# A change to a kernel

A Trainium2 kernel in raw Bass. Each change is traced through the code before it is run; then its result is given, and at the end why.

## The inputs

From the reference program:

~~~python
kernel_name = 'mk_flamingo_gated_d1_seqx_r4_7100e9'
~~~

The reference program's inputs, by name, type and shape:

~~~text
x: float32 [32, 112, 256]
ctx_1024: float32 [32, 375, 256]
g_xattn: float32 [1]
g_ffn: float32 [1]
L0_xattn_wq: float32 [256, 256]
L0_xattn_bq: float32 [256]
L0_xattn_wk: float32 [256, 256]
L0_xattn_bk: float32 [256]
L0_xattn_wv: float32 [256, 256]
L0_xattn_bv: float32 [256]
L0_xattn_wo: float32 [256, 256]
L0_xattn_bo: float32 [256]
L0_ffn_router_w: float32 [256, 8]
L0_ffn_w1: float32 [256, 1024]
L0_ffn_b1: float32 [1024]
L0_ffn_w2: float32 [1024, 256]
L0_ffn_b2: float32 [256]
~~~

## The kernel

This version passes the check below. Parts that the changes do not touch are left out, as marked.

~~~python
from contextlib import ExitStack
import concourse.bass as bass
from concourse import mybir
F32 = mybir.dt.float32
F32R = mybir.dt.float32r
ALU = mybir.AluOpType
ACT = mybir.ActivationFunctionType
AX = mybir.AxisListType
NB, SQ, D = 32, 112, 256
SK = 375
SKP = SK + 1
NH, DH = 16, 16
NPAIR = NH // 2
FF, NE = 1024, 8
GB = 2
NG = NB // GB
TOK = GB * SQ
DC = D // 128
FC = FF // 128
KC, KN = 3, SK // 3
SCALE = float(DH) ** -0.5
EPS = 1e-5
LAG = 4
RING = 4
VW = DH + 1
HR = 3
W2_PART = 2
def stages(text):
    out, head = [], 0
    for word in text.split():
        name, _, i = word.partition(".")
        if name == "s":
            i, head = head, head + 1
        out.append((name, int(i or 0)))
    return out
ORDER = [stages(text) for text in (
    """m ks kl cl qs xl ct mt s k.0 x2t s k.1 l1 s n1 up.0 s up.1 lo.0 n2 up.2 lo.1 s up.3 lo.2 up.4 lo.3 s
       up.5 lo.4 up.6 lo.5 s up.7 lo.6 xn s rt lo.7 st.0 s rx xt st.1 v.0 st.2 s st.3 q.0 st.4 s q.1 st.5 s
       st.6 wo st.7 s st.8 s v.1 st.9 s st.10 s st.11 v.2 pv.0 pv.1 pv.2 pv.3 au""",
    """m ql ks kl cl ol ct mt s k.0 n1 s k.1 rw.0 s n2 rw.1 v.0 rw.2 s v.1 s rw.3 wo s st.0 rw.4 s st.1 rw.5
       dh.0 rw.6 st.2 s rw.7 st.3 s dn.0 st.4 s st.5 s dh.1 st.6 s st.7 dn.1 st.8 s st.9 s s st.10 s st.11
       v.2 pv.0 pv.1 pv.2 pv.3 au x2n xb""")]
SPECIAL = {k: stages(text) for k, text in (
    (-2, """l1 wk wq ct.1 cl.1 lw1 xn xt q.0 q.1 qs k.0 k.1 ks wv tg v.0 v.1 v.2"""),
    (-1, """ql kl.1 ct.1 cl.1 k.0 k.1 ks v.0 v.1 v.2"""),
    (0, """l1 xn w1 ct.1 on.1 qs kl.1 cl.1 wl xt q.0 q.1 s s s s s s s s s k.0 s s k.1 s s v.0 s s v.1 v.2 s ks
       ct on"""),
    (1, """m cl.1 kl.1 ql ks xl.1 kl ol mt s k.0 n1 s k.1 s v.0 s v.1 s v.2 s st.0 s st.1 s st.2 s st.3 s st.4 s
       st.5 s st.6 s st.7 s st.8 s st.9 s st.10 st.11 pv.0 pv.1 pv.2 pv.3 au ct on bo xb.1 xb"""),
    (2, """m cl.1 ks lw2.0 kl cl qs xl mt s k.0 l1 s k.1 s n1 s n2 s s wr s xn s ct on st.0 s xt st.1 v.0 st.2 s
       w2.0 lw2.1 st.3 q.0 st.4 s q.1 st.5 s st.6 wo st.7 s st.8 s v.1 st.9 s st.10 s st.11 v.2 pv.0 pv.1
       pv.2 pv.3 au"""),
    (3, """m ql ks w2.1 lw2.2 kl cl ol ct mt s k.0 n1 s k.1 s n2 v.0 s v.1 s wo s st.0 s st.1 st.2 s st.3 s st.4
       s st.5 s st.6 s st.7 s st.8 s w2.2 lw2.3 st.9 s s st.10 st.11 v.2 pv.0 pv.1 pv.2 pv.3 au x2n xb"""),
    (4, """m ks kl cl qs xl ct mt s k.0 s x2t s k.1 l1 s n1 w2.3 up.0 s up.1 lo.0 n2 up.2 lo.1 s up.3 lo.2 up.4
       lo.3 s up.5 lo.4 up.6 lo.5 s up.7 lo.6 xn s rt lo.7 st.0 s rx xt st.1 v.0 st.2 s st.3 q.0 st.4 s q.1
       st.5 s st.6 wo st.7 s st.8 s v.1 st.9 s st.10 st.11 v.2 pv.0 pv.1 pv.2 pv.3 au"""),
    (-3, """"""),
    (32, """m mt x2t n1 up.0 up.1 lo.0 up.2 lo.1 n2 up.3 lo.2 up.4 lo.3 up.5 lo.4 up.6 lo.5 up.7 lo.6 rt lo.7
       st.0 rx st.1 wo st.2 rw.0 rw.1 st.3 rw.2 rw.3 dh.0 st.4 rw.4 rw.5 st.5 rw.6 st.6 rw.7 st.7 dn.0 st.8
       st.9 st.10 st.11 pv.0 pv.1 pv.2 pv.3 au"""),
    (33, """n1 dh.1 n2 wo x2n dn.1 ol"""),
    (34, """x2t up.0 up.1 lo.0 up.2 lo.1 up.3 lo.2 up.4 lo.3 up.5 lo.4 up.6 lo.5 up.7 lo.6 rt rx lo.7"""),
    (35, """rw.0 rw.1 rw.2 rw.3 rw.4 rw.5 rw.6 rw.7 dh.0 dh.1 dn.0 dn.1 ol"""),
)}
def banks(order):
    users = [x for x in order if x[0] in ("k", "v", "wo", "up", "q", "dh")]
    of = {stage: n % 2 for n, stage in enumerate(users)}
    return of | {("dn", i): p for (op, i), p in of.items() if op == "dh"}
class At:
    def __init__(self, it, k):
        self.it, self.k = it, k
        self.j = k % GB
        self.ring = k % RING
        self.par = k % 2
        self.gpar = (k // GB) % 2
        self.gquad = (k // GB) % 4
        self.order = SPECIAL.get(k, ORDER[self.j])
        self.banks = banks(self.order)
        self.exists = not isinstance(it, int) or 0 <= k < NB
    def shift(self, d):
        return At(self.it, self.k + d)
    def count(self, per, off=0):
        return self.it * (8 * per) + self.k * per + off
    def group(self, per=1, off=0):
        return self.it * (8 // GB * per) + (self.k // GB) * per + off
def past(value):
    return not isinstance(value, int) or value > 0
def held(engine, passed, *waits):
    for s, v in waits:
        if past(v):
            engine.wait_ge(s, v)
            engine.sem_inc(passed, 1)
def build(nc, x, ctxT, g_xattn, g_ffn, wq, bq, wk, bk, wv, bv, wo, bo, wr, w1, b1, w2, b2, out):
    with ExitStack() as ctx:
        def sb(name, shape, dt=F32):
            return ctx.enter_context(nc.sbuf_tensor(name, shape, dt))
        def ps(name):
            return ctx.enter_context(nc.psum_tensor(name, [128, 512], F32))
        def sem(name):
            return ctx.enter_context(nc.semaphore(name))
        WQ = [sb("WQ_HI", [128, DC, D], F32R), sb("WQ_LO", [128, DC, D], F32R)]
        WK = [sb("WK_HI", [128, DC, D], F32R), sb("WK_LO", [128, DC, D], F32R)]
        WV = [sb("WV_HI", [128, DC, D], F32R), sb("WV_LO", [128, DC, D], F32R)]
        WO = sb("WO", [128, DC, D])
        WR = sb("WR", [128, DC, NE])
# ... lines 107 to 109 left out
        BQ = sb("BQ", [128, DC])
        BK = sb("BK", [128, DC])
        B1 = sb("B1", [128, FC])
        BV = sb("BV", [KN, D])
        BO = sb("BO", [SQ, D])
        B2 = sb("B2", [SQ, D])
        GATE = sb("GATE", [128, 2])
        TG = sb("TG", [128, 2])
        IDENT = sb("IDENT", [128, 128])
        MHALF = sb("MHALF", [SQ, GB])
        X = sb("X", [SQ, 4, GB, D])
        CTRAW = sb("CTRAW", [128, DC, SK])
        CT = [sb("CT_HI", [128, 2, DC, SKP], F32R), sb("CT_LO", [128, 2, DC, SKP], F32R)]
# ... lines 123 to 126 left out
        XN = sb("XN", [SQ, GB, D])
        XT = [sb("XT_HI", [128, DC, TOK], F32R), sb("XT_LO", [128, DC, TOK], F32R)]
        QHI = sb("QHI", [128, DC, TOK], F32R)
        QLO = sb("QLO", [128, DC, TOK], F32R)
        QS = sb("QS", [128, NH, RING * SQ], F32R)
        KHI = sb("KHI", [128, DC, SK], F32R)
        KLO = sb("KLO", [128, DC, SK], F32R)
        KS = sb("KS", [128, RING, NPAIR, SKP], F32R)
        VA = sb("VA", [KN, RING, KC, NH, VW])
        NEGM = sb("NEGM", [SQ, 2, NH])
        MHI = sb("MHI", [NH, SQ], F32R)
        MLO = sb("MLO", [NH, SQ], F32R)
        PROBS = sb("PROBS", [128, KC * NH * SQ])
        AU = sb("AU", [128, 4 * SQ])
        RINV = sb("RINV", [SQ, 4, 4])
        AN = sb("AN", [SQ, 4, 4, DH])
        ANT = sb("ANT", [128, DC, SQ])
# ... lines 144 to 148 left out
        HG = sb("HG", [128, HR, TOK])
        HT = [sb("HT_HI", [128, FC, TOK], F32R), sb("HT_LO", [128, FC, TOK], F32R)]
        LG = sb("LG", [SQ, GB, NE])
        SORTED = sb("SORTED", [SQ, GB, NE])
        DIFF = sb("DIFF", [SQ, GB, NE])
        ER = sb("ER", [SQ, GB, NE])
        ZR = sb("ZR", [SQ, 4, GB])
        PR = sb("PR", [SQ, GB, 2])
        WN = sb("WN", [SQ, GB, 2])
        WS = sb("WS", [SQ, GB])
        WT = sb("WT", [SQ, GB])
        KD = nc.dram_tensor("k_parts", (2, 2, NPAIR, 32, SK), F32, kind="Internal").ap()
        QD = nc.dram_tensor("q_parts", (2, 2, DC, 4, DH, TOK), F32, kind="Internal").ap()
        S_BANK = [ps("S0"), ps("S1")]
        T_BANK = [ps("T0"), ps("T1")]
        P_BANK = [ps("P0"), ps("P1")]
        OT = ps("OT")
        TR = ps("TR")
        sp_passed = sem("sp_passed")
        dve_passed = sem("dve_passed")
        pool_passed = sem("pool_passed")
# ... lines 170 to 185 left out
        ct_hi_done = sem("ct_hi_done")
        ct_lo_done = sem("ct_lo_done")
        pool_zeroed = sem("pool_zeroed")
        dve_zeroed = sem("dve_zeroed")
# ... lines 190 to 202 left out
        q_ready = sem("q_ready")
        qhi_done = sem("qhi_done")
        qlo_done = sem("qlo_done")
        qs_loaded = sem("qs_loaded")
        k_ready = sem("k_ready")
        khi_done = sem("khi_done")
        klo_done = sem("klo_done")
        ks_loaded = sem("ks_loaded")
        khi_stored = sem("khi_stored")
        klo_stored = sem("klo_stored")
        qhi_stored = sem("qhi_stored")
        qlo_stored = sem("qlo_stored")
        v_ready = sem("v_ready")
        v_done = sem("v_done")
        s_ready = sem("s_ready")
# ... lines 218 to 222 left out
        st_ready = sem("st_ready")
# ... lines 224 to 257 left out
        dn_ready = sem("dn_ready")
        y_done = sem("y_done")
        out_stored = sem("out_stored")
        QS_LOADS = 3 * 2
        N_PROJ = 1 + 2
        N_REST = 1 + 2 + 2
        TURNED = TR[:, 0:DC * TOK].rearrange("p (c n) -> p c n", c=DC)
        B2W = XN[:, 0, :]
        PT = PROBS[:, :].rearrange("p (k n) -> p k n", k=KC)
        def raw(first, chunks, width):
            return PROBS[:, first:first + chunks * width].rearrange("p (c n) -> p c n", c=chunks)
        W1_IN, WK_IN, WV_IN, WQ_IN = raw(0, DC, FF), raw(DC * FF, DC, D), raw(DC * (FF + D), DC, D), raw(DC * (FF + 2 * D), DC, D)
        W2_IN = HG[:, :, :].rearrange("p r n -> p (r n)")[:, 0:W2_PART * D].rearrange("p (c n) -> p c n", c=W2_PART)
        def w2_part(i):
            return slice(W2_PART * i, min(W2_PART * (i + 1), FC))
        SPLIT = {"wk": (WK_IN, WK, wk_loaded, wk_split), "wq": (WQ_IN, WQ, wq_loaded, wq_split),
                 "wv": (WV_IN, WV, wv_loaded, wv_split), "w1": (W1_IN, W1, w1_loaded, w1_split)}
        block = ctx.enter_context(nc.Block())
        def run(engine, step):
            for k in range(-3, NB + LAG):
                step(At(0, k))
        @block.sync
        def _(sp):
            def load(dst, src, loaded):
                sp.dma_start(dst, src).then_inc(loaded, 16)
            load(X[:, 0, :, :], x[0:GB].rearrange("j q d -> q j d"), x_loaded[0])
            load(WQ_IN, wq.rearrange("(c p) n -> p c n", p=128), wq_loaded)
            load(CTRAW[:, :, :], ctxT[0].rearrange("p (c n) -> p c n", c=DC), ct_loaded)
            load(WK_IN, wk.rearrange("(c p) n -> p c n", p=128), wk_loaded)
# ... lines 287 to 292 left out
            load(X[:, 1, :, :], x[GB:2 * GB].rearrange("j q d -> q j d"), x_loaded[1])
            def at(first, n):
                return slice(first, first + n) if isinstance(first, int) else bass.ds(sp.snap(first), n)
            def stack_q(g):
                cols = slice(GB * g.gpar * SQ, GB * (g.gpar + 1) * SQ)
                for row, part in ((0, 0), (1, 0), (2, 1)):
                    for hh in range(2):
                        r0 = 32 * row + DH * hh
                        sp.dma_start(QS[r0:r0 + DH, hh:NH:2, cols].bitcast(F32),
                                     QD[part, hh].rearrange("c p r n -> r (c p) n")).then_inc(qs_loaded, 16)
            def step(b):
                for op, i in b.order:
                    q = b.shift(-i)
                    nxt, nn, n4 = q.shift(1), q.shift(2), q.shift(4)
                    prv, ng, pg = q.shift(-1), q.shift(GB), q.shift(-LAG)
                    if op == "lw1":
                        load(W1_IN, w1.rearrange("(c p) n -> p c n", p=128), w1_loaded)
                    if op == "lw2":
# ... lines 311 to 321 left out
                    if op == "m" and prv.exists:
                        cols = slice(prv.ring * SQ, (prv.ring + 1) * SQ)
                        held(sp, sp_passed, (mhi_done, prv.count(1, 1)))
                        sp.dma_start(QS[96:97, :, cols].bitcast(F32), MHI[:, :].bitcast(F32)).then_inc(m_loaded, 16)
                        held(sp, sp_passed, (mlo_done, prv.count(1, 1)))
                        sp.dma_start(QS[97:98, :, cols].bitcast(F32), MLO[:, :].bitcast(F32)).then_inc(m_loaded, 16)
                    if op == "ql" and nxt.exists:
                        held(sp, sp_passed, (qhi_stored, nxt.group(32, 32)), (qlo_stored, nxt.group(32, 32)),
                             (st_ready, q.group(12 * GB)))
                        if q.k == -1:
                            sp.wait_ge(pool_zeroed, 3)
                            sp.wait_ge(dve_zeroed, 5)
                        stack_q(nxt)
                    if op == "ks" and nn.exists:
                        held(sp, sp_passed, (ks_loaded, nn.count(48, -48)), (khi_done, nn.count(2, 2)))
                        sp.dma_start(KD[nn.par, 0].rearrange("(c p) r n -> (p r) c n", c=DC),
                                     KHI[:, :, :].bitcast(F32)).then_inc(khi_stored, 16)
                        held(sp, sp_passed, (klo_done, nn.count(2, 2)))
                        sp.dma_start(KD[nn.par, 1].rearrange("(c p) r n -> (p r) c n", c=DC),
                                     KLO[:, :, :].bitcast(F32)).then_inc(klo_stored, 16)
                    if op == "kl" and nn.exists:
                        held(sp, sp_passed, (st_ready, nn.count(12, -36)), (khi_stored, nn.count(16, 16)))
                        for row in (0, 2):
                            sp.dma_start(KS[32 * row:32 * row + 32, nn.ring, :, 0:SK].bitcast(F32),
                                         KD[nn.par, 0].rearrange("g r n -> r g n")).then_inc(ks_loaded, 16)
                        held(sp, sp_passed, (klo_stored, nn.count(16, 16)))
                        sp.dma_start(KS[32:64, nn.ring, :, 0:SK].bitcast(F32),
                                     KD[nn.par, 1].rearrange("g r n -> r g n")).then_inc(ks_loaded, 16)
                    if op == "cl" and n4.exists:
                        src = ctxT[n4.k:n4.k + 1].rearrange("o p (c n) -> (o p) c n", c=DC)
                        held(sp, sp_passed, (ct_lo_done, n4.count(1)))
                        sp.dma_start(CTRAW[:, :, :], src).then_inc(ct_loaded, 16)
                    if op == "qs" and ng.exists:
                        held(sp, sp_passed, (qs_loaded, ng.group(QS_LOADS * 16)), (qhi_done, ng.group(DC, DC)))
                        for hh in range(2):
                            sp.dma_start(QD[0, hh].rearrange("c p r n -> (p r) c n"),
                                         QHI[64 * hh:64 * hh + 64, :, :].bitcast(F32)).then_inc(qhi_stored, 16)
                        held(sp, sp_passed, (qlo_done, ng.group(DC, DC)))
                        for hh in range(2):
                            sp.dma_start(QD[1, hh].rearrange("c p r n -> (p r) c n"),
                                         QLO[64 * hh:64 * hh + 64, :, :].bitcast(F32)).then_inc(qlo_stored, 16)
                    if op == "xl" and q.exists and q.shift(2 * GB).exists:
                        src = x[at(q.group(GB, 2 * GB), GB)].rearrange("j q d -> q j d")
                        held(sp, sp_passed, (x1_done, q.group(GB, -GB)), (xn_done, q.group(GB, GB)))
                        sp.dma_start(X[:, q.shift(2 * GB).gquad, :, :], src).then_inc(x_loaded[q.gpar], 16)
                    if op == "ol" and pg.exists:
                        dst = out[at(pg.group(GB), GB)].rearrange("j q d -> q j d")
                        held(sp, sp_passed, (y_done, pg.group(GB, 2 * GB)))
                        sp.dma_start(dst, X1[:, pg.gpar, :, :]).then_inc(out_stored, 16)
            run(sp, step)
            sp.wait_ge(out_stored, 16 * NG)
        @block.gpsimd
        def _(pool):
            pool.memset(MHALF[:, :], -0.5).then_inc(pool_zeroed, 1)
            pool.memset(VA[:, :, :, :, DH:VW], 1.0).then_inc(pool_zeroed, 1)
            pool.memset(QS[:, 0:NH // 2, :].bitcast(F32), 0.0).then_inc(pool_zeroed, 1)
            pool.memset(IDENT[:, :], 0.0).then_inc(ident_done, 1)
            pool.wait_ge(ident_done, 1)
            pool.affine_select(out=IDENT[:, :], in_=IDENT[:, :], compare_op=ALU.not_equal, fill=1.0,
                               base=0, pattern=[[-1, 128]], channel_multiplier=1).then_inc(ident_done, 1)
            pool.wait_ge(pool_zeroed, 3)
            pool.wait_ge(dve_zeroed, 3)
            converted = [0]
            def rstd(mv, ve, res, ve_sem, res_sem, n):
                pool.tensor_scalar(ve[:, :], mv[:, :, 1], EPS, None, ALU.add).then_inc(ve_sem, 1)
                pool.wait_ge(ve_sem, n)
                pool.tensor_tensor(res[:, :], ve[:, :], MHALF[:, :], ALU.pow).then_inc(res_sem, 1)
            def step(b):
                ng, lg, pg = b.shift(GB), b.shift(-GB), b.shift(-LAG)
                for op, i in b.order:
                    if op == "bo":
                        pool.wait_ge(tanh_done, 1)
                        pool.wait_ge(rest_loaded, 16 * N_REST)
                        pool.tensor_scalar(BO[:, :], BO[:, :], TG[0:SQ, 0:1], None, ALU.mult).then_inc(bo_done, 1)
                        pool.wait_ge(bo_done, 1)
                    if op == "ct" and b.shift(3 - i).exists:
                        n3 = b.shift(3 - i)
                        held(pool, pool_passed, (v_ready, n3.shift(-2).count(3, 3)), (ct_loaded, n3.count(16, 16)))
                        pool.tensor_copy(CT[0][:, n3.par, :, 0:SK], CTRAW[:, :, :]).then_inc(ct_hi_done, 1)
                        pool.wait_ge(ct_hi_done, n3.count(1, 1))
                        pool.tensor_tensor(CT[1][:, n3.par, :, 0:SK], CTRAW[:, :, :],
                                           CT[0][:, n3.par, :, 0:SK].bitcast(F32), ALU.subtract).then_inc(ct_lo_done, 1)
                        converted[0] = n3.k + 1
                    if op == "on":
                        slot = b.k + 1 - i
                        pool.wait_ge(ct_lo_done, converted[0])
                        pool.memset(KS[96:98, slot, :, :].bitcast(F32), 1.0).then_inc(ones_done, 1)
                        pool.wait_ge(ones_done, slot + 1)
                    if op == "lo" and pg.exists:
                        if i == 0 and past(pg.group(GB)):
                            pool.wait_ge(dn_ready, pg.group(GB))
                        pool.wait_ge(gelu_done, pg.group(FC, i + 1))
                        pool.tensor_copy(HT[0][:, i, :], HG[:, i % HR, :]).then_inc(hthi_done, 1)
                        pool.wait_ge(hthi_done, pg.group(FC, i + 1))
                        pool.tensor_tensor(HT[1][:, i, :], HG[:, i % HR, :], HT[0][:, i, :].bitcast(F32),
                                           ALU.subtract).then_inc(htlo_done, 1)
                    if op == "l1" and ng.exists:
                        held(pool, pool_passed, (mv1_done, ng.group(GB, GB)))
                        rstd(MV1[:, :], VE1, RSTD1, ve1_done, rstd1_done, ng.group(1, 1))
                    if op == "x2n" and lg.exists:
                        held(pool, pool_passed, (mv2_done, lg.group(GB, GB)))
                        rstd(MV2[:, lg.gpar], VE2, RSTD2, ve2_done, rstd2_done, lg.group(1, 1))
                    if op == "rw" and i == 7 and pg.exists:
                        for t in range(GB):
                            held(pool, pool_passed, (wt_done, pg.group(1, 1)), (x1b_done, pg.group(GB, t)))
                            pool.tensor_scalar(B2W, B2[:, :], WT[:, t:t + 1], None, ALU.mult).then_inc(b2w_done, 1)
                            pool.wait_ge(b2w_done, pg.group(GB, t + 1))
                            pool.tensor_tensor(X1[:, pg.gpar, t, :], X1[:, pg.gpar, t, :], B2W,
                                               ALU.add).then_inc(x1b_done, 1)
                    if op == "xb" and b.shift(1 - 2 * i).exists:
                        nxt = b.shift(1 - 2 * i)
                        held(pool, pool_passed, (xn_done, nxt.group(GB, GB)))
                        pool.tensor_tensor(X[:, nxt.gquad, :, :], X[:, nxt.gquad, :, :],
                                           BO[:, :].unsqueeze(1).to_broadcast([SQ, GB, D]), ALU.add).then_inc(xb_done, 1)
            run(pool, step)
        @block.scalar
        def _(act):
            def step(b):
# ... lines 440 to 443 left out
                for stage in b.order:
                    op, i = stage
                    bank = P_BANK[b.banks.get(stage, 0)]
                    if op in SPLIT:
                        raw_in, parts, loaded, split = SPLIT[op]
                        act.wait_ge(loaded, 16)
                        act.activation(parts[0][:, :, :], raw_in, ACT.Copy).then_inc(split, 1)
                    if op == "w2":
                        part = w2_part(i)
                        act.wait_ge(w2_loaded, 16 * (i + 1))
                        act.activation(W2[0][:, part, :], W2_IN[:, 0:part.stop - part.start, :],
                                       ACT.Copy).then_inc(w2_split, 1)
                    if op == "tg":
                        act.wait_ge(proj_loaded, 16 * N_PROJ)
                        act.activation(TG[:, :], GATE[:, :], ACT.Tanh).then_inc(tanh_done, 1)
                    if op == "mt" and prv.exists:
                        act.wait_ge(mt_ready, prv.count(1, 1))
                        if past(prv.count(32)):
                            act.wait_ge(m_loaded, prv.count(32))
                        act.activation(MHI[:, :], TR[0:NH, 0:SQ], ACT.Copy).then_inc(mhi_done, 1)
                    if op == "k" and nn.exists:
                        if nn.k == 0:
                            act.wait_ge(bias_loaded, 32)
                        act.wait_ge(k_ready, nn.count(2, i + 1))
                        if past(nn.count(16)):
                            act.wait_ge(khi_stored, nn.count(16))
                        act.activation(KHI[:, i, :], bank[:, 0:SK], ACT.Identity,
                                       bias=BK[:, i:i + 1]).then_inc(khi_done, 1)
                    if op == "xt" and ng.exists:
                        act.wait_ge(xt_ready, ng.group(1, 1))
                        if pg.exists:
                            act.wait_ge(lg_ready, pg.group(1, 1))
                        act.activation(XT[0][:, :, :], TURNED, ACT.Copy).then_inc(xthi_done, 1)
                    if op == "q" and ng.exists:
                        if ng.k == 0:
                            act.wait_ge(bias_loaded, 32)
                        act.wait_ge(q_ready, ng.group(DC, i + 1))
                        if past(ng.group(32)):
                            act.wait_ge(qhi_stored, ng.group(32))
                        act.activation(QHI[:, i, :], bank[:, 0:TOK], ACT.Identity,
                                       bias=BQ[:, i:i + 1]).then_inc(qhi_done, 1)
                    if op == "st" and prv.exists:
                        pp, k = i // KC, i % KC
                        if prv.k == 0 and i == 0:
                            for split in (wk_split, wq_split, wv_split, w1_split):
                                act.wait_ge(split, 2)
                        act.wait_ge(st_ready, prv.count(12, i + 1))
                        if past(prv.count(4, pp - 3)):
                            act.wait_ge(pv_done, prv.count(4, pp - 3))
# ... lines 493 to 521 left out
        def _(dve):
            dve.memset(KS[:, :, :, SK:SKP].bitcast(F32), 0.0).then_inc(dve_zeroed, 1)
            for part in CT:
                dve.memset(part[:, :, :, SK:SKP].bitcast(F32), 0.0).then_inc(dve_zeroed, 1)
            dve.memset(QS[:, NH // 2:NH, :].bitcast(F32), 0.0).then_inc(dve_zeroed, 1)
            dve.memset(OT[:, :], 0.0).then_inc(dve_zeroed, 1)
            dve.memset(ZR[:, :, :], 0.0).then_inc(lg_done, 1)
            dve.memset(WT[:, :], 0.0).then_inc(y_done, GB)
            dve.wait_ge(lg_done, 1)
            dve.wait_ge(y_done, GB)
            dve.wait_ge(dve_zeroed, 5)
            def step(b):
                nn, prv, pp2 = b.shift(2), b.shift(-1), b.shift(-2)
                ng, lg, pg = b.shift(GB), b.shift(-GB), b.shift(-LAG)
                for stage in b.order:
# ... lines 537 to 543 left out
                    if op == "w2":
                        part = w2_part(i)
                        dve.wait_ge(w2_split, 2 * i + 1)
                        dve.tensor_tensor(W2[1][:, part, :], W2_IN[:, 0:part.stop - part.start, :],
                                          W2[0][:, part, :].bitcast(F32), ALU.subtract).then_inc(w2_split, 1)
                    if op == "tg":
                        dve.wait_ge(tanh_done, 1)
# ... lines 551 to 562 left out
                    if op == "s" and b.exists:
                        dve.wait_ge(s_ready, b.count(16, i + 1))
                        if i == 0 and past(b.count(1, -1)):
                            dve.wait_ge(mt_ready, b.count(1, -1))
                        dve.tensor_reduce(NEGM[:, b.par, i:i + 1], S_BANK[i % 2][0:SQ, 0:SK], AX.X, ALU.max,
                                          negate=True).then_inc(max_done, 1)
                    if op == "k" and nn.exists:
                        if nn.k == 0:
                            dve.wait_ge(bias_loaded, 32)
                        dve.wait_ge(khi_done, nn.count(2, i + 1))
                        if past(nn.count(16)):
                            dve.wait_ge(klo_stored, nn.count(16))
                        dve.scalar_tensor_tensor(out=KLO[:, i, :], in0=bank[:, 0:SK], scalar=BK[:, i:i + 1],
                                                 in1=KHI[:, i, :].bitcast(F32), op0=ALU.add,
                                                 op1=ALU.subtract).then_inc(klo_done, 1)
                    if op == "q" and ng.exists:
                        if ng.k == 0:
                            dve.wait_ge(bias_loaded, 32)
                        dve.wait_ge(qhi_done, ng.group(DC, i + 1))
                        if past(ng.group(32)):
                            dve.wait_ge(qlo_stored, ng.group(32))
                        dve.scalar_tensor_tensor(out=QLO[:, i, :], in0=bank[:, 0:TOK],
                                                 scalar=BQ[:, i:i + 1], in1=QHI[:, i, :].bitcast(F32),
                                                 op0=ALU.add, op1=ALU.subtract).then_inc(qlo_done, 1)
                    if op == "v" and nn.exists:
                        dve.wait_ge(v_ready, nn.count(3, i + 1))
                        if i == 0 and past(nn.count(4, -12)):
                            dve.wait_ge(pv_done, nn.count(4, -12))
                        dve.tensor_tensor(VA[:, nn.ring, i, :, 0:DH],
                                          bank[0:KN, 0:D].rearrange("p (h d) -> p h d", h=NH),
                                          BV[:, :].rearrange("p (h d) -> p h d", h=NH), ALU.add).then_inc(v_done, 1)
                    if op == "n1" and pp2.exists:
                        turned = TR[0:SQ, 0:512].rearrange("p (s j e) -> p s j e", s=4, j=4)
                        dve.wait_ge(ot_turned, pp2.count(1, 1))
                        dve.reciprocal(RINV[:, :, :], turned[:, :, :, DH]).then_inc(rinv_done, 1)
                        dve.wait_ge(rinv_done, pp2.count(1, 1))
                        if past(pp2.count(1)):
# ... lines 600 to 603 left out
                    if op == "wo" and pp2.exists:
# ... lines 605 to 615 left out
                        if pp2.j == 0:
                            held(dve, dve_passed, (x2n_done, pp2.group(GB, -GB)))
                        dve.bn_aggr(MV2[:, pp2.gpar, pp2.j, :], BST2[:, pp2.j, :]).then_inc(mv2_done, 1)
                    if op == "l1" and ng.exists:
                        dve.wait_ge(x_loaded[ng.gpar], ng.it * (8 // GB // 2 * 16) + ng.k // GB // 2 * 16 + 16)
                        for t in range(GB):
                            dve.bn_stats(BST1[:, t, :], X[:, ng.gquad, t, :]).then_inc(stats1_done, 1)
# ... lines 623 to 693 left out
        def _(pe):
            pe.wait_ge(dve_zeroed, 3)
            pe.wait_ge(ident_done, 2)
            last = {0: [], 1: [], "TR": []}
            def take(bank, read_sem, value):
                for s, n in last[bank]:
                    pe.wait_ge(s, n)
                last[bank] = [(read_sem, value)]
            def exact(out, lhs, rhs, chunks=range(DC), first=0, last=DC - 1):
                for c in chunks:
                    for n, (a, w) in enumerate(((0, 0), (0, 1), (1, 0))):
                        mm = pe.matmul(out, lhs(a, c), rhs(w, c), start=(c == first and n == 0),
                                       stop=(c == last and n == 2))
                return mm
            def step(b):
                nn, prv, pp2 = b.shift(2), b.shift(-1), b.shift(-2)
                ng, pg = b.shift(GB), b.shift(-LAG)
                for stage in b.order:
                    op, i = stage
                    p = b.banks.get(stage, 0)
                    if op == "mt" and prv.exists:
                        take("TR", mlo_done, prv.count(1, 1))
                        pe.wait_ge(max_done, prv.count(16, 16))
                        pe.transpose(TR[0:NH, 0:SQ], NEGM[:, prv.par, :], IDENT[0:SQ, 0:SQ]).then_inc(mt_ready, 1)
                    if op == "s" and b.exists:
                        if i == 0:
                            if b.k == 0:
                                pe.wait_ge(pool_zeroed, 3)
                                pe.wait_ge(dve_zeroed, 5)
                            pe.wait_ge(ks_loaded, b.count(48, 48))
                            pe.wait_ge(qs_loaded, b.group(QS_LOADS * 16, QS_LOADS * 16))
                        if past(b.count(16, i - 1)):
                            pe.wait_ge(max_done, b.count(16, i - 1))
                        pe.matmul(S_BANK[i % 2][0:SQ, 0:SKP], QS[0:96, i, b.ring * SQ:(b.ring + 1) * SQ],
                                  KS[0:96, b.ring, i // 2, :], start=True, stop=True).then_inc(s_ready, 1)
                    if op == "st" and prv.exists:
                        pp, k = i // KC, i % KC
                        if i == 0:
# ... lines 732 to 736 left out
                        for r in range(2):
                            pair = 2 * pp + r
                            mm = pe.matmul(T_BANK[i % 2][0:KN, r * 2 * SQ:(r + 1) * 2 * SQ],
                                           KS[0:98, prv.ring, pair, k * KN:(k + 1) * KN],
                                           QS[0:98, 2 * pair:2 * pair + 2, prv.ring * SQ:(prv.ring + 1) * SQ],
                                           start=True, stop=True)
                        mm.then_inc(st_ready, 1)
                    if op == "pv" and prv.exists:
                        if i == 0:
# ... lines 746 to 780 left out
                    if op == "k" and nn.exists:
# ... lines 782 to 784 left out
                        if i == 0:
                            pe.wait_ge(ct_lo_done, nn.count(1, 1))
                        exact(P_BANK[p][:, 0:SKP], lambda part, c: WK[part][:, c, i * 128:(i + 1) * 128],
                              lambda part, c: CT[part][:, nn.par, c, :]).then_inc(k_ready, 1)
                    if op == "v" and nn.exists:
                        take(p, v_done, nn.count(3, i + 1))
                        if nn.k == 0:
                            pe.wait_ge(wv_split, 2)
                        exact(P_BANK[p][0:KN, 0:D], lambda part, c: CT[part][:, nn.par, c, i * KN:(i + 1) * KN],
                              lambda part, c: WV[part][:, c, :]).then_inc(v_ready, 1)
                    if op == "xt" and ng.exists:
                        take("TR", xtlo_done, ng.group(1, 1))
                        pe.wait_ge(xn_done, ng.group(GB, GB))
# ... lines 798 to 802 left out
                    if op == "q" and ng.exists:
# ... lines 804 to 807 left out
                        exact(P_BANK[p][:, 0:TOK], lambda part, c: WQ[part][:, c, i * 128:(i + 1) * 128],
                              lambda part, c: XT[part][:, c, :]).then_inc(q_ready, 1)
                    if op == "x2t" and pg.exists:
                        take("TR", x2tlo_done, pg.group(1, 1))
# ... lines 812 to 817 left out
                    if op == "up" and pg.exists:
# ... lines 819 to 822 left out
                        exact(P_BANK[p][:, 0:TOK], lambda part, c: W1[part][:, c, i * 128:(i + 1) * 128],
                              lambda part, c: XT[part][:, c, :]).then_inc(up_ready, 1)
                    if op == "rt" and pg.exists:
                        take("TR", lg_done, pg.group(1, 2))
# ... lines 827 to 849 left out
def kernel(**inputs):
# ... lines 851 to 853 left out
    def columns(v):
        return np.ascontiguousarray(np.reshape(v, (-1, 128)).T)
    def heads_apart(w):
        return np.ascontiguousarray(w.reshape(-1, DC, 4, 2, DH).transpose(0, 1, 3, 2, 4).reshape(w.shape))
# ... lines 858 to 879 left out
    aps = {n: nc.dram_tensor(f"in_{n}", v.shape, mybir.dt.from_np(v.dtype), kind="ExternalInput").ap()
           for n, v in laid.items()}
    out = nc.dram_tensor("out_y", (NB, SQ, D), F32, kind="ExternalOutput").ap()
# ... lines 883 to 886 left out
~~~

## The check

Each version is built for the chip and then run in the instruction-level simulator with its race detector on. The run must end, and the outputs must be finite and agree with the reference within bounds. A version can fail by a data race, a semaphore race, a deadlock, NaN or inf, wrong values, a read of memory that it has not written, or a refusal by the build. The simulator fills memory that was never written with NaN and refuses most reads of bytes that still belong to an earlier tile.

## Change 1, to the kernel above

~~~diff
--- before.py
+++ after.py
@@ -34,27 +34,26 @@
         out.append((name, int(i or 0)))
     return out
 ORDER = [stages(text) for text in (
-    """m ks kl cl qs xl ct mt s k.0 x2t s k.1 l1 s n1 up.0 s up.1 lo.0 n2 up.2 lo.1 s up.3 lo.2 up.4 lo.3 s
-       up.5 lo.4 up.6 lo.5 s up.7 lo.6 xn s rt lo.7 st.0 s rx xt st.1 v.0 st.2 s st.3 q.0 st.4 s q.1 st.5 s
-       st.6 wo st.7 s st.8 s v.1 st.9 s st.10 s st.11 v.2 pv.0 pv.1 pv.2 pv.3 au""",
-    """m ql ks kl cl ol ct mt s k.0 n1 s k.1 rw.0 s n2 rw.1 v.0 rw.2 s v.1 s rw.3 wo s st.0 rw.4 s st.1 rw.5
+    """m km cl xl ct mt s k.0 x2t s k.1 l1 s n1 up.0 s up.1 lo.0 n2 up.2 lo.1 s up.3 lo.2 up.4 lo.3 s up.5
+       lo.4 up.6 lo.5 s up.7 lo.6 xn s rt lo.7 st.0 s rx xt st.1 v.0 st.2 s st.3 q.0 st.4 s q.1 st.5 s st.6
+       wo st.7 s st.8 s v.1 st.9 s st.10 s st.11 v.2 pv.0 pv.1 pv.2 pv.3 au""",
+    """m qm km cl ol ct mt s k.0 n1 s k.1 rw.0 s n2 rw.1 v.0 rw.2 s v.1 s rw.3 wo s st.0 rw.4 s st.1 rw.5
        dh.0 rw.6 st.2 s rw.7 st.3 s dn.0 st.4 s st.5 s dh.1 st.6 s st.7 dn.1 st.8 s st.9 s s st.10 s st.11
        v.2 pv.0 pv.1 pv.2 pv.3 au x2n xb""")]
 SPECIAL = {k: stages(text) for k, text in (
-    (-2, """l1 wk wq ct.1 cl.1 lw1 xn xt q.0 q.1 qs k.0 k.1 ks wv tg v.0 v.1 v.2"""),
-    (-1, """ql kl.1 ct.1 cl.1 k.0 k.1 ks v.0 v.1 v.2"""),
-    (0, """l1 xn w1 ct.1 on.1 qs kl.1 cl.1 wl xt q.0 q.1 s s s s s s s s s k.0 s s k.1 s s v.0 s s v.1 v.2 s ks
-       ct on"""),
-    (1, """m cl.1 kl.1 ql ks xl.1 kl ol mt s k.0 n1 s k.1 s v.0 s v.1 s v.2 s st.0 s st.1 s st.2 s st.3 s st.4 s
+    (-2, """l1 wk wq ct.1 cl.1 lw1 xn xt q.0 q.1 wv k.0 k.1 qa tg v.0 v.1 v.2"""),
+    (-1, """w1 qm km.1 ct.1 cl.1 v.0 v.1 v.2 k.0 k.1 km"""),
+    (0, """l1 ct.1 on.1 cl.1 wl s s s xn s s xt s s s q.0 s s q.1 s s s k.0 s k.1 s s v.0 v.1 v.2 km ct on"""),
+    (1, """xl.1 m cl.1 lw2.0 qm km ol mt s k.0 n1 s k.1 s v.0 s v.1 s v.2 s st.0 s st.1 s st.2 s st.3 s st.4 s
        st.5 s st.6 s st.7 s st.8 s st.9 s st.10 st.11 pv.0 pv.1 pv.2 pv.3 au ct on bo xb.1 xb"""),
-    (2, """m cl.1 ks lw2.0 kl cl qs xl mt s k.0 l1 s k.1 s n1 s n2 s s wr s xn s ct on st.0 s xt st.1 v.0 st.2 s
-       w2.0 lw2.1 st.3 q.0 st.4 s q.1 st.5 s st.6 wo st.7 s st.8 s v.1 st.9 s st.10 s st.11 v.2 pv.0 pv.1
-       pv.2 pv.3 au"""),
-    (3, """m ql ks w2.1 lw2.2 kl cl ol ct mt s k.0 n1 s k.1 s n2 v.0 s v.1 s wo s st.0 s st.1 st.2 s st.3 s st.4
-       s st.5 s st.6 s st.7 s st.8 s w2.2 lw2.3 st.9 s s st.10 st.11 v.2 pv.0 pv.1 pv.2 pv.3 au x2n xb"""),
-    (4, """m ks kl cl qs xl ct mt s k.0 s x2t s k.1 l1 s n1 w2.3 up.0 s up.1 lo.0 n2 up.2 lo.1 s up.3 lo.2 up.4
-       lo.3 s up.5 lo.4 up.6 lo.5 s up.7 lo.6 xn s rt lo.7 st.0 s rx xt st.1 v.0 st.2 s st.3 q.0 st.4 s q.1
-       st.5 s st.6 wo st.7 s st.8 s v.1 st.9 s st.10 st.11 v.2 pv.0 pv.1 pv.2 pv.3 au"""),
+    (2, """m cl.1 w2.0 km lw2.1 cl xl mt s k.0 l1 s k.1 s n1 s n2 s s wr s xn s ct on st.0 s xt st.1 v.0 st.2 s
+       st.3 q.0 st.4 s q.1 st.5 s st.6 wo st.7 s st.8 s v.1 st.9 s st.10 s st.11 v.2 w2.1 pv.0 pv.1 pv.2
+       pv.3 au"""),
+    (3, """m lw2.2 qm lw2.3 km cl ol ct mt s k.0 n1 s k.1 s n2 v.0 s v.1 s wo w2.2 s st.0 s st.1 st.2 s st.3 s
+       st.4 s st.5 s st.6 s st.7 s st.8 s st.9 s s w2.3 st.10 st.11 v.2 pv.0 pv.1 pv.2 pv.3 au x2n xb"""),
+    (4, """m km cl xl ct mt s k.0 s x2t s k.1 l1 s n1 up.0 s up.1 lo.0 n2 up.2 lo.1 s up.3 lo.2 up.4 lo.3 s up.5
+       lo.4 up.6 lo.5 s up.7 lo.6 xn s rt lo.7 st.0 s rx xt st.1 v.0 st.2 s st.3 q.0 st.4 s q.1 st.5 s st.6
+       wo st.7 s st.8 s v.1 st.9 s st.10 st.11 v.2 pv.0 pv.1 pv.2 pv.3 au"""),
     (-3, """"""),
     (32, """m mt x2t n1 up.0 up.1 lo.0 up.2 lo.1 n2 up.3 lo.2 up.4 lo.3 up.5 lo.4 up.6 lo.5 up.7 lo.6 rt lo.7
        st.0 rx st.1 wo st.2 rw.0 rw.1 st.3 rw.2 rw.3 dh.0 st.4 rw.4 rw.5 st.5 rw.6 st.6 rw.7 st.7 dn.0 st.8
@@ -82,6 +81,10 @@
         return At(self.it, self.k + d)
     def count(self, per, off=0):
         return self.it * (8 * per) + self.k * per + off
+    def turn(self, per):
+        return (self.k // 2 + 1) * per
+    def group_turn(self, per):
+        return (self.k // GB // 2 + 1) * per
     def group(self, per=1, off=0):
         return self.it * (8 // GB * per) + (self.k // GB) * per + off
 def past(value):
@@ -157,8 +160,6 @@
         WN = sb("WN", [SQ, GB, 2])
         WS = sb("WS", [SQ, GB])
         WT = sb("WT", [SQ, GB])
-        KD = nc.dram_tensor("k_parts", (2, 2, NPAIR, 32, SK), F32, kind="Internal").ap()
-        QD = nc.dram_tensor("q_parts", (2, 2, DC, 4, DH, TOK), F32, kind="Internal").ap()
         S_BANK = [ps("S0"), ps("S1")]
         T_BANK = [ps("T0"), ps("T1")]
         P_BANK = [ps("P0"), ps("P1")]
@@ -203,15 +204,13 @@
         q_ready = sem("q_ready")
         qhi_done = sem("qhi_done")
         qlo_done = sem("qlo_done")
-        qs_loaded = sem("qs_loaded")
+        qhi_moved = [sem("qhi_moved0"), sem("qhi_moved1")]
+        qlo_moved = [sem("qlo_moved0"), sem("qlo_moved1")]
         k_ready = sem("k_ready")
         khi_done = sem("khi_done")
         klo_done = sem("klo_done")
-        ks_loaded = sem("ks_loaded")
-        khi_stored = sem("khi_stored")
-        klo_stored = sem("klo_stored")
-        qhi_stored = sem("qhi_stored")
-        qlo_stored = sem("qlo_stored")
+        khi_moved = [sem("khi_moved0"), sem("khi_moved1")]
+        klo_moved = [sem("klo_moved0"), sem("klo_moved1")]
         v_ready = sem("v_ready")
         v_done = sem("v_done")
         s_ready = sem("s_ready")
@@ -258,7 +257,8 @@
         dn_ready = sem("dn_ready")
         y_done = sem("y_done")
         out_stored = sem("out_stored")
-        QS_LOADS = 3 * 2
+        KHI_MOVES, KLO_MOVES = 2 * 4 * 16, 4 * 16
+        QHI_MOVES, QLO_MOVES = 2 * 2 * 4 * 16, 2 * 4 * 16
         N_PROJ = 1 + 2
         N_REST = 1 + 2 + 2
         TURNED = TR[:, 0:DC * TOK].rearrange("p (c n) -> p c n", c=DC)
@@ -276,6 +276,19 @@
         def run(engine, step):
             for k in range(-3, NB + LAG):
                 step(At(0, k))
+        def move_q(engine, g, row):
+            cols = slice(GB * g.gpar * SQ, GB * (g.gpar + 1) * SQ)
+            part, moved = (QLO, qlo_moved) if row == 2 else (QHI, qhi_moved)
+            for hh in range(2):
+                for p in range(4):
+                    r0, c0 = 32 * row + DH * hh, 64 * hh + DH * p
+                    engine.dma_start(QS[r0:r0 + DH, 2 * p + hh:NH:8, cols].bitcast(F32),
+                                     part[c0:c0 + DH, :, :].bitcast(F32)).then_inc(moved[g.gpar], 16)
+        def move_k(engine, b, row):
+            part, moved = (KLO, klo_moved) if row == 1 else (KHI, khi_moved)
+            for p in range(4):
+                engine.dma_start(KS[32 * row:32 * row + 32, b.ring, p:NPAIR:4, 0:SK].bitcast(F32),
+                                 part[32 * p:32 * p + 32, :, :].bitcast(F32)).then_inc(moved[b.par], 16)
         @block.sync
         def _(sp):
             def load(dst, src, loaded):
@@ -293,13 +306,6 @@
             load(X[:, 1, :, :], x[GB:2 * GB].rearrange("j q d -> q j d"), x_loaded[1])
             def at(first, n):
                 return slice(first, first + n) if isinstance(first, int) else bass.ds(sp.snap(first), n)
-            def stack_q(g):
-                cols = slice(GB * g.gpar * SQ, GB * (g.gpar + 1) * SQ)
-                for row, part in ((0, 0), (1, 0), (2, 1)):
-                    for hh in range(2):
-                        r0 = 32 * row + DH * hh
-                        sp.dma_start(QS[r0:r0 + DH, hh:NH:2, cols].bitcast(F32),
-                                     QD[part, hh].rearrange("c p r n -> r (c p) n")).then_inc(qs_loaded, 16)
             def step(b):
                 for op, i in b.order:
                     q = b.shift(-i)
@@ -325,41 +331,26 @@
                         sp.dma_start(QS[96:97, :, cols].bitcast(F32), MHI[:, :].bitcast(F32)).then_inc(m_loaded, 16)
                         held(sp, sp_passed, (mlo_done, prv.count(1, 1)))
                         sp.dma_start(QS[97:98, :, cols].bitcast(F32), MLO[:, :].bitcast(F32)).then_inc(m_loaded, 16)
-                    if op == "ql" and nxt.exists:
-                        held(sp, sp_passed, (qhi_stored, nxt.group(32, 32)), (qlo_stored, nxt.group(32, 32)),
-                             (st_ready, q.group(12 * GB)))
-                        if q.k == -1:
+                    if op == "qm" and nxt.exists:
+                        held(sp, sp_passed, (qhi_done, nxt.group(DC, DC)), (st_ready, q.group(12 * GB)))
+                        if nxt.k == 0:
                             sp.wait_ge(pool_zeroed, 3)
                             sp.wait_ge(dve_zeroed, 5)
-                        stack_q(nxt)
-                    if op == "ks" and nn.exists:
-                        held(sp, sp_passed, (ks_loaded, nn.count(48, -48)), (khi_done, nn.count(2, 2)))
-                        sp.dma_start(KD[nn.par, 0].rearrange("(c p) r n -> (p r) c n", c=DC),
-                                     KHI[:, :, :].bitcast(F32)).then_inc(khi_stored, 16)
+                        move_q(sp, nxt, 0)
+                        if nxt.k:
+                            move_q(sp, nxt, 1)
+                            held(sp, sp_passed, (qlo_done, nxt.group(DC, DC)))
+                            move_q(sp, nxt, 2)
+                    if op == "km" and nn.exists:
+                        held(sp, sp_passed, (st_ready, nn.count(12, -36)), (khi_done, nn.count(2, 2)))
+                        move_k(sp, nn, 0)
+                        move_k(sp, nn, 2)
                         held(sp, sp_passed, (klo_done, nn.count(2, 2)))
-                        sp.dma_start(KD[nn.par, 1].rearrange("(c p) r n -> (p r) c n", c=DC),
-                                     KLO[:, :, :].bitcast(F32)).then_inc(klo_stored, 16)
-                    if op == "kl" and nn.exists:
-                        held(sp, sp_passed, (st_ready, nn.count(12, -36)), (khi_stored, nn.count(16, 16)))
-                        for row in (0, 2):
-                            sp.dma_start(KS[32 * row:32 * row + 32, nn.ring, :, 0:SK].bitcast(F32),
-                                         KD[nn.par, 0].rearrange("g r n -> r g n")).then_inc(ks_loaded, 16)
-                        held(sp, sp_passed, (klo_stored, nn.count(16, 16)))
-                        sp.dma_start(KS[32:64, nn.ring, :, 0:SK].bitcast(F32),
-                                     KD[nn.par, 1].rearrange("g r n -> r g n")).then_inc(ks_loaded, 16)
+                        move_k(sp, nn, 1)
                     if op == "cl" and n4.exists:
                         src = ctxT[n4.k:n4.k + 1].rearrange("o p (c n) -> (o p) c n", c=DC)
                         held(sp, sp_passed, (ct_lo_done, n4.count(1)))
                         sp.dma_start(CTRAW[:, :, :], src).then_inc(ct_loaded, 16)
-                    if op == "qs" and ng.exists:
-                        held(sp, sp_passed, (qs_loaded, ng.group(QS_LOADS * 16)), (qhi_done, ng.group(DC, DC)))
-                        for hh in range(2):
-                            sp.dma_start(QD[0, hh].rearrange("c p r n -> (p r) c n"),
-                                         QHI[64 * hh:64 * hh + 64, :, :].bitcast(F32)).then_inc(qhi_stored, 16)
-                        held(sp, sp_passed, (qlo_done, ng.group(DC, DC)))
-                        for hh in range(2):
-                            sp.dma_start(QD[1, hh].rearrange("c p r n -> (p r) c n"),
-                                         QLO[64 * hh:64 * hh + 64, :, :].bitcast(F32)).then_inc(qlo_stored, 16)
                     if op == "xl" and q.exists and q.shift(2 * GB).exists:
                         src = x[at(q.group(GB, 2 * GB), GB)].rearrange("j q d -> q j d")
                         held(sp, sp_passed, (x1_done, q.group(GB, -GB)), (xn_done, q.group(GB, GB)))
@@ -453,6 +444,13 @@
                         act.wait_ge(w2_loaded, 16 * (i + 1))
                         act.activation(W2[0][:, part, :], W2_IN[:, 0:part.stop - part.start, :],
                                        ACT.Copy).then_inc(w2_split, 1)
+                    if op == "qa":
+                        act.wait_ge(pool_zeroed, 3)
+                        act.wait_ge(dve_zeroed, 5)
+                        act.wait_ge(qhi_done, DC)
+                        move_q(act, ng, 1)
+                        act.wait_ge(qlo_done, DC)
+                        move_q(act, ng, 2)
                     if op == "tg":
                         act.wait_ge(proj_loaded, 16 * N_PROJ)
                         act.activation(TG[:, :], GATE[:, :], ACT.Tanh).then_inc(tanh_done, 1)
@@ -465,8 +463,9 @@
                         if nn.k == 0:
                             act.wait_ge(bias_loaded, 32)
                         act.wait_ge(k_ready, nn.count(2, i + 1))
-                        if past(nn.count(16)):
-                            act.wait_ge(khi_stored, nn.count(16))
+                        if nn.k > 0:
+                            last = nn.shift(-1)
+                            act.wait_ge(khi_moved[last.par], last.turn(KHI_MOVES))
                         act.activation(KHI[:, i, :], bank[:, 0:SK], ACT.Identity,
                                        bias=BK[:, i:i + 1]).then_inc(khi_done, 1)
                     if op == "xt" and ng.exists:
@@ -478,8 +477,9 @@
                         if ng.k == 0:
                             act.wait_ge(bias_loaded, 32)
                         act.wait_ge(q_ready, ng.group(DC, i + 1))
-                        if past(ng.group(32)):
-                            act.wait_ge(qhi_stored, ng.group(32))
+                        if ng.k > 0:
+                            last = ng.shift(-GB)
+                            act.wait_ge(qhi_moved[last.gpar], last.group_turn(QHI_MOVES))
                         act.activation(QHI[:, i, :], bank[:, 0:TOK], ACT.Identity,
                                        bias=BQ[:, i:i + 1]).then_inc(qhi_done, 1)
                     if op == "st" and prv.exists:
@@ -570,8 +570,9 @@
                         if nn.k == 0:
                             dve.wait_ge(bias_loaded, 32)
                         dve.wait_ge(khi_done, nn.count(2, i + 1))
-                        if past(nn.count(16)):
-                            dve.wait_ge(klo_stored, nn.count(16))
+                        if nn.k > 0:
+                            last = nn.shift(-1)
+                            dve.wait_ge(klo_moved[last.par], last.turn(KLO_MOVES))
                         dve.scalar_tensor_tensor(out=KLO[:, i, :], in0=bank[:, 0:SK], scalar=BK[:, i:i + 1],
                                                  in1=KHI[:, i, :].bitcast(F32), op0=ALU.add,
                                                  op1=ALU.subtract).then_inc(klo_done, 1)
@@ -579,8 +580,9 @@
                         if ng.k == 0:
                             dve.wait_ge(bias_loaded, 32)
                         dve.wait_ge(qhi_done, ng.group(DC, i + 1))
-                        if past(ng.group(32)):
-                            dve.wait_ge(qlo_stored, ng.group(32))
+                        if ng.k > 0:
+                            last = ng.shift(-GB)
+                            dve.wait_ge(qlo_moved[last.gpar], last.group_turn(QLO_MOVES))
                         dve.scalar_tensor_tensor(out=QLO[:, i, :], in0=bank[:, 0:TOK],
                                                  scalar=BQ[:, i:i + 1], in1=QHI[:, i, :].bitcast(F32),
                                                  op0=ALU.add, op1=ALU.subtract).then_inc(qlo_done, 1)
@@ -720,8 +722,10 @@
                             if b.k == 0:
                                 pe.wait_ge(pool_zeroed, 3)
                                 pe.wait_ge(dve_zeroed, 5)
-                            pe.wait_ge(ks_loaded, b.count(48, 48))
-                            pe.wait_ge(qs_loaded, b.group(QS_LOADS * 16, QS_LOADS * 16))
+                            pe.wait_ge(khi_moved[b.par], b.turn(KHI_MOVES))
+                            pe.wait_ge(klo_moved[b.par], b.turn(KLO_MOVES))
+                            pe.wait_ge(qhi_moved[b.gpar], b.group_turn(QHI_MOVES))
+                            pe.wait_ge(qlo_moved[b.gpar], b.group_turn(QLO_MOVES))
                         if past(b.count(16, i - 1)):
                             pe.wait_ge(max_done, b.count(16, i - 1))
                         pe.matmul(S_BANK[i % 2][0:SQ, 0:SKP], QS[0:96, i, b.ring * SQ:(b.ring + 1) * SQ],
~~~

### Trace

1. Hunks, in order.
 - ORDER and SPECIAL: `qs`, `ql`, `ks`, `kl` give way to `qm`, `km`, `qa`. Steps -2 to 4 are reordered; step -1 becomes `w1 qm km.1 ct.1 cl.1 v.0 v.1 v.2 k.0 k.1 km`.
 - `At`: `turn`, `group_turn`.
 - DRAM tensors KD and QD removed.
 - Semaphores: six removed, eight added (`khi_moved`, `klo_moved`, `qhi_moved`, `qlo_moved`, two each).
 - Constants `KHI_MOVES` 128, `KLO_MOVES` 64, `QHI_MOVES` 256, `QLO_MOVES` 128.
 - `move_q`, `move_k`: SBUF to SBUF DMAs into QS and KS.
 - SP: `stack_q` and four ops replaced by `qm` and `km`.
 - ACT: `qa`; `k` and `q` wait on the moved semaphores.
 - DVE: the same for KLO and QLO.
 - PE: four waits at `s` head 0.

2. Does `move_k` keep the layout? The old store placed KHI partition 32p+r, chunk c at pair 4c+p, row r. The new destination `p:NPAIR:4` is pairs p and p+4, for c = 0 and 1, with shape [32, 2, 375] on both sides. Rows 0 and 2 take KHI and row 1 takes KLO, as before. Partitions are dim 0 on both sides. It agrees.

3. Does `move_q`? The old head was hh + 2(4c+p), read from partition 64hh+16p+r. The new one is `2*p+hh:NH:8`, heads 2p+hh and 2p+hh+8, from `c0 = 64*hh + DH*p`. Both sides are [16, 2, 224]. Rows 0 and 1 take QHI, row 2 takes QLO. It agrees.

4. Do the counts fit? Per image KHI has 2 rows × 4 DMAs × 16 = 128, KLO 64. Per group QHI has 2×2×4×16 = 256, QLO 128. Image 0 waits for 128 on `khi_moved[0]`, image 2 for 256, image 31 for 16×128 = 2048 on `khi_moved[1]`. Group 0 is shared: ACT's `qa` in step -2 moves rows 1 and 2, SP's `qm` in step -1 moves row 0 (`if nxt.k:` skips the rest). That is 128+128 for QHI and 128 for QLO. They fit.

5. Can increments of image b+2 satisfy the wait of image b? SP issues image b+2 only after `khi_done` of b+2. ACT made that after waiting for `khi_moved` of b+1, and, one image earlier, of b. The full 128 of image b has therefore landed before any increment of b+2. DVE's `klo_moved` chain does the same, and for Q the `last = ng.shift(-GB)` wait does it. The Trainium skill says only the full 16 per DMA means all data landed; every wait here asks for whole totals. No semaphore race.

6. Are QS and KS free when overwritten? `km` holds on `st_ready` 12·nn−36: for nn = 4, 12, the last `st` of image 0, which had ring slot 0. `qm` at b = 3 writes group 2 in gpar 0 and waits for `st_ready` 24, images 0 and 1. Initial zeroing: `qa` and the first `qm` wait for `pool_zeroed` 3 and `dve_zeroed` 5. Those lines close it.

7. Is KHI or KLO overwritten while DMAs still read it? ACT's `k` waits `khi_moved[last.par]` at the previous image's total and DVE's waits `klo_moved` likewise. For image 1 in step -1 these need `km.1`, which SP issues in the same step before anything that needs image 1. No cycle there: `km.1` needs `khi_done` 2 and `klo_done` 2, from step -2.

8. The reordering of step -1. The old order was `ct.1 cl.1 k.0 k.1 ks v.0 v.1 v.2`; the new one has all three `v` before `k.0`. In step -1, nn = 1. Which PE line waits for the converted context of image 1? The `k` block has `if i == 0: pe.wait_ge(ct_lo_done, nn.count(1, 1))`, that is `ct_lo_done` >= 2. The `v` block, wholly printed, has `take(p, v_done, ...)`, the `wv_split` wait for `nn.k == 0` only, then `exact(...)` reading `CT[part][:, nn.par, c, ...]`. It leaned on `k.0` going first on PE.

9. Can another wait order `v.0` of image 1 behind Pool's writes? Banks in step -2: q.0 P0, q.1 P1, k.0 P0, k.1 P1, v.0 P0, v.1 P1, v.2 P0. In step -1: v.0 P0, v.1 P1, v.2 P0, k.0 P1, k.1 P0. So `v.0` takes P0 and waits for `v_done` 3 (v.2 of image 0), and `v.1` waits for `v_done` 2. DVE makes those from `v_ready` of image 0, BV and its own earlier step -2 work. Step -2's `k.0` asked only for `ct_lo_done` >= 1. The `w1`, `qm` and `km.1` of step -1 have no PE branch before `v.0`. PE lines left out for `xt`, `q` and `k` in step -2 are not seen, but their ops concern group 0 and image 0.

10. Where does the write sit? Pool's `ct.1` in step -1 has n3 = 1. Its `held` asks `v_ready` of image -1, 0 and so skipped, and `ct_loaded` >= 32. Then `tensor_copy(CT[0][:, 1, :, 0:SK], ...)` increments `ct_hi_done` to 2 and the subtract into CT[1] increments `ct_lo_done` to 2. CTRAW for image 1 comes from SP's `cl.1` in step -2, which waits for `ct_lo_done` >= 1. Nothing in that chain is something PE waited for at `v.0`. So the read of `CT[0][:, 1, ...]` and `CT[1][:, 1, ...]` by the nine-plus matmuls of `v.0` is unordered against Pool's two writes. This holds whatever the timing; if PE comes first, those columns were never written (only column SK was zeroed).

11. Does `v` before `k` also break reuse of CT? Pool's `ct` for image 3 in step 0 waits `v_ready` 6, image 1, which no longer implies that image 1's `k` has read. It also waits `ct_loaded` 64; SP's `cl.1` in step 0 that makes it follows `km` of step -1, which held on `khi_done` 4 and `klo_done` 4. That orders `k` of image 1 first. Closed.

12. Other places. KLO of image 1 against bank reuse: q.0 of step 0 takes P0 and waits for k.1's reader, q.1 takes P1 likewise. ACT's local name `last` is assigned before each use. The lw2 and w2 moves rest partly on left-out SP lines (311 to 321), so no claim there. In steps 0 to 31, `k.0` precedes `v.0` in every list, so the missing wait matters only in step -1.

13. Forecast. Data mapping, counts and the moved semaphores hold. What fails is `v.0` of image 1, an unordered SBUF read on PE against Pool's conversion, present on every schedule and met in the prologue. The race detector should report it; a read of unwritten CT is the alternative only if PE runs ahead.

Verdict before the run: it fails with a data race (chance of passing: 5 in 100).

### Result

The version failed with a data race.

~~~text
RaceCondition: Single-core race (core 0)
READ(CT_HI) without proper synchronization with prior op WRITE(CT_HI) which is Pool instruction #15, but this READ is only synchronized with Pool instructions through #14.
Prior Instruction I-1528 :  PL TensorCopy out=[dt.float32r@CT_HI_set+752:[[1504, 128], [376, 2], [1, 375]]] in=[dt.float32@CTRAW_set:[[750, 128], [1, 750]]]  update:S[ct_hi_done]++1
Current Instruction I-8003 :  PE Matmult wait:S[v_done]>=3 out=[dt.float32@P0_set:[[512, 125], [1, 256]]] in=[dt.float32r@WV_HI_set:[[512, 128], [1, 256]], dt.float32r@CT_HI_set+752:[[1504, 128], [1, 125]]] start_tensor_calc=True stop_tensor_calc=False tile_size=(128, 128) tile_position=(0, 0) 
~~~

## Trying a fix

Steps 8 to 10 of the trace found it: offset 752 = 2 × 376 is parity 1, image 1, and the Matmult waiting for `v_done` >= 3 is its `v.0`; Pool's TensorCopy is #15. A `ct_lo_done` wait inside `v` lets the new order stay.

~~~diff
--- before.py
+++ after.py
@@ -793,4 +793,6 @@
                     if op == "v" and nn.exists:
                         take(p, v_done, nn.count(3, i + 1))
+                        if i == 0:
+                            pe.wait_ge(ct_lo_done, nn.count(1, 1))
                         if nn.k == 0:
                             pe.wait_ge(wv_split, 2)
~~~

For image 1 the wait asks `ct_lo_done` >= 2, which follows both conversions, so `v.0` to `v.2` and the later `k` are ordered. Pool reaches that count without needing `v` of image 1, so no cycle arises. Later increments follow the counted ones through `cl`, so the count is safe. The remaining risk is a hidden fault in the reordered `w2` and `xn` stages, whose lines are partly left out. Chance of passing: 84 in 100.

The patched version passed the check.

The pass confirms that the `ct_lo_done` wait in `v` orders the reads and that no second fault shows in the simulator; it was not run on a chip. The patch cures the fault and keeps the new order of step -1. It gives up only an overlap that was never safe. From step 0 on `k.0` goes first and already waits for the same count, so the added wait orders nothing more there.

## Why change 1 failed

The rule: a stage's read must be ordered after another engine's write of its data, by a wait of its own, by a wait that an earlier instruction on its engine made, or by a chain of other waits. Before the change `k.0` ran first on PE and its wait covered `v.0`. Pool makes the counted increment after both halves are written. The Trainium skill's architecture page says engines run in parallel and synchronise only through semaphores, so a chip could also read unconverted context. That is not run.

The trace in hindsight. The forecast was right. Step 8 decided it: the `ct_lo_done` wait stands in the `k` branch alone, and `v` now goes first.

Step 10 is false in "the nine-plus matmuls of `v.0`": `exact` loops over two chunks and three part pairs, so there are six, four reading CT_HI and two CT_LO.

Step 9 rested partly on left-out PE lines for `xt`, `q` and `k`. The message settles that doubt, since it shows PE synchronised with Pool only up to the instruction before the write. Step 12 left the `w2` loading open. The failed run does not settle it; the patched version passed with that reordering in place.

To carry over. When a schedule list is reordered, check that each stage is still ordered after the writes of the data it reads, because an earlier stage on the same engine may have held the only wait that did so.
